# A change to a kernel

A Trainium2 kernel in Tile. Each change is traced through the code before it is run; then its result is given, and at the end why.

## The inputs

From the reference program:

~~~python
kernel_name = 'mk_prb_d1_jaxref_r4_92c536'
~~~

The reference program's inputs, by name, type and shape:

~~~text
L0_attn_x: float32 [4, 1024, 256]
L0_attn_W_qkv: float32 [256, 768]
L0_attn_b_qkv: float32 [768]
L0_attn_W_out: float32 [256, 256]
L0_attn_b_out: float32 [256]
L0_ffn_w_gate: float32 [16, 256]
L0_ffn_w1_e: float32 [16, 128, 256]
L0_ffn_w3_e: float32 [16, 128, 256]
L0_ffn_w2_e: float32 [16, 256, 128]
L0_ffn_w1_s: float32 [256, 256]
L0_ffn_w3_s: float32 [256, 256]
L0_ffn_w2_s: float32 [256, 256]
~~~

## The kernel

This version passes the check below. Parts that the changes do not touch are left out, as marked.

~~~python
from contextlib import ExitStack
import concourse.bass as bass
import concourse.tile as tile
from concourse import mybir
from concourse.masks import make_identity
from concourse._compat import with_exitstack
F32 = mybir.dt.float32
I32 = mybir.dt.int32
AF = mybir.ActivationFunctionType
ALU = mybir.AluOpType
AX = mybir.AxisListType
PSUM = bass.MemoryType.PSUM
P = 128
B, T, C = 4, 1024, 256
H, DH = 16, 16
NC_ = C // P
TT = T // P
NT = B * TT
NG = H // 4
E, F = 16, 128
FS = 256
G, EG = 4, 4
TOPK_G, TOPK = 2, 4
VS = DH + 1
VW = H * VS + 16
HALF = 512
QT = 4
SL = 256
R = SL // P
PAIRS = (NT * P * TOPK // P + E - 1 + R - 1) // R
TILES = PAIRS * R
SLOTS = TILES * P
WE = 2 * NC_ * F + C
STEPS = B * NG * 2 * TT
PROJECT = 29
ROUTE_FROM = 9
PUT_FROM = 33
TILES_FROM = 98
SHARED = ((10, 36),)
GET_AHEAD = 3
FILL_FROM, FILLS = 9, 8
FFN_AHEAD = 3
# ... lines 43 to 61 left out
):
    nc = tc.nc
    xf = x.rearrange("b t c -> (b t) c")
    outf = out.rearrange("b t c -> (b t) c")
    keep = ctx.enter_context(tc.tile_pool(name="keep", bufs=1))
    dram = ctx.enter_context(tc.tile_pool(name="dram", bufs=1, space=bass.MemoryType.DRAM))
    banks = ctx.enter_context(tc.tile_pool(name="banks", bufs=8, space=PSUM))
    k = Kit(tc, banks)
    k.ident = keep.tile([P, P], F32, name="ident")
    make_identity(nc, k.ident)
    power = keep.tile([P, QT], F32, name="power")
    nc.gpsimd.memset(power, -0.5)
    k.slot_i = keep.tile([P, NT, TOPK], I32, name="slot_i")
    k.wk = keep.tile([P, NT, TOPK], F32, name="wk")
    k.tile_e = keep.tile([P, TILES], I32, name="tile_e")
    wqkv_sb = keep.tile([P, NC_, 3 * C + E], F32, name="wqkv_sb")
    bqk_sb = keep.tile([P, 2 * C], F32, name="bqk_sb")
    bv_sb = keep.tile([P, NC_], F32, name="bv_sb")
    wout_sb = keep.tile([P, NC_, C], F32, name="wout_sb")
    cos_sb = keep.tile([P, TT, DH], F32, name="cos_sb")
    sin_sb = keep.tile([P, TT, DH], F32, name="sin_sb")
    k.bo_sb = keep.tile([P, C], F32, name="bo_sb")
    k.w1s_sb = keep.tile([P, NC_, FS], F32, name="w1s_sb")
    k.w3s_sb = keep.tile([P, NC_, FS], F32, name="w3s_sb")
    k.w2s_sb = keep.tile([P, FS // P, C], F32, name="w2s_sb")
    k.xnd = dram.tile([NT * P, C], F32, name="xnd")
    k.xnTd = dram.tile([B, P, NC_, T], F32, name="xnTd")
    k.xs = dram.tile([SLOTS, C], F32, name="xs")
    k.ys = dram.tile([SLOTS, C], F32, name="ys")
    k.we = dram.tile([E * P, WE], F32, name="we")
    k.acc = dram.tile([NT * P, C], F32, name="acc")
    k.xf, k.outf = xf, outf
    att = Attention(ctx, k, wqkv_sb, bqk_sb, bv_sb, wout_sb, cos_sb, sin_sb)
    k.xnTp = ctx.enter_context(tc.tile_pool(name="xnTp", bufs=2))
    xnT = {}
    rt = tc.tile_pool(name="rt", bufs=1, side="right")
    rt_pool = rt.__enter__()
    logits = rt_pool.tile([P, NT, E], F32, name="logits", tag="logits")
    ff = ctx.enter_context(tc.tile_pool(name="ff", bufs=2))
    norm = Norm(k, att, ff, keep, logits, power)
    att.logits = logits
    wg_sb = wqkv_sb[:, :, 3 * C :]
    nc.scalar.dma_start(out=wg_sb, in_=w_gate.rearrange("(c p) e -> p c e", p=P))
    wg2 = keep.tile([P, NC_, 2, E], F32, name="wg2")
# ... lines 106 to 117 left out
    att.xnT = xnT = norm.xnT
# ... lines 119 to 150 left out
    def weights():
        nc.scalar.dma_start(out=k.w1s_sb, in_=w1s.rearrange("(c p) f -> p c f", p=P))
        nc.scalar.dma_start(out=k.w3s_sb, in_=w3s.rearrange("(c p) f -> p c f", p=P))
        nc.scalar.dma_start(out=k.w2s_sb, in_=w2s.rearrange("(c p) h -> p c h", p=P))
        k.sp(wout_sb, w_out.rearrange("(c p) f -> p c f", p=P))
    def fill(n):
        if n == 0:
            k.zero = ff.tile([P, QT, C], F32, name="zero", tag="st")
            nc.gpsimd.memset(k.zero, 0.0)
        i0, i1 = n * PAIRS // FILLS, (n + 1) * PAIRS // FILLS
        ins = nc.scalar.dma_start(
            out=k.xs[i0 * SL : i1 * SL, :].rearrange("(i p r) c -> p i (r c)", p=P, r=R),
            in_=k.zero[:, :R, :].rearrange("p r c -> p (r c)").unsqueeze(1).to_broadcast(
                [P, i1 - i0, R * C]
            ),
        )
        tc.keep_in_program_order(ins)
    k.at_step = {1: weights}
# ... lines 169 to 171 left out
    def line_up(n):
        if n < 2 * NC_:
            i, c = divmod(n, NC_)
            w = (w1, w3)[i][c * P : (c + 1) * P, :].rearrange("p (e f) -> p e f", f=F)
            to = of_e[:, :, n * F : (n + 1) * F]
        else:
            w = w2.rearrange("p (e f) -> p e f", f=C)
            to = of_e[:, :, 2 * NC_ * F :]
        nc.scalar.dma_start(out=to, in_=w)
    for n in range(5):
        k.at_step[FILL_FROM + 2 * FILLS + 3 * n] = lambda n=n: line_up(n)
    beside = Beside(k, xnT, ff)
    routing_tensor = []
    routing = route(k, rt_pool, logits, routing_tensor)
    shared = beside.shared_units()
    n_put = NT * TOPK
    done = {"shared": 0}
    tiles, ex = None, None
    def pieces(step):
        nonlocal tiles
        now = norm.pieces(step, att.own(step))
        while routing_tensor:
            now.append(routing_tensor.pop(0))
        due = 0
        if SHARED[0][0] <= step:
            due = min(SHARED[0][1], 1 + (step - SHARED[0][0]) * 3 // 7)
        if tiles is not None and not tiles:
            due = min(len(shared), SHARED[0][1] + (step - TILES_FROM - PAIRS) * 2 // 5)
        while done["shared"] < due:
            now.append(shared[done["shared"]])
            done["shared"] += 1
        if step == TILES_FROM:
            tiles = beside.expert_units(ex.enter_context(ex_pool()))
        if tiles:
            now.append(tiles.pop(0))
            if not tiles:
                done["tiles"] = step
        return now
    def ex_pool():
        return tc.tile_pool(name="ex", bufs=2, side="right")
    def advance():
        nonlocal routing
        if routing is not None and next(routing, "end") == "end":
            routing = None
            rt.__exit__(None, None, None)
    ex = ExitStack()
    now = pieces(0)
    for step in range(STEPS):
        beside.tick()
        norm.moves(step)
        if step in k.at_step:
# ... lines 223 to 230 left out
        if step > done.get("tiles", STEPS):
            if beside.got == 0:
                ex.close()
                beside.rows = att.rows = ctx.enter_context(
                    tc.tile_pool(name="gp", bufs=4, side="right")
# ... lines 236 to 239 left out
        att.step(now, bool(then) and (step + 1 > 6 or step + 1 in norm.gates), bits)
        now = then
    beside.flush()
    att.last_steps()
class Kit:
    def __init__(self, tc, banks):
        self.tc, self.nc, self.banks = tc, tc.nc, banks
        self.last_sp = self.last_exp = None
        self.ranking = self.slots_known = False
        self.summed = 0
    def pe(self, ins):
        self.tc.keep_in_program_order(ins)
    def bank(self, shape, name):
        return self.banks.tile(shape, F32, name=name, tag="b")
    def sp(self, out, in_):
        ins = self.nc.sync.dma_start(out=out, in_=in_)
        self.tc.keep_in_program_order(ins)
        self.last_sp = ins.ins
    def paced(self, ins):
        self.tc.add_manual_dep(
            ins,
            self.pace.name,
            mybir.DependencyInfo(mybir.DependencyClass.Sync, mybir.DependencyReason.DATA),
            reason="pace",
        )
    def rows(self, dram, t, n):
        return dram[t * P : (t + n) * P, :].rearrange("(t p) c -> p t c", p=P)
class Norm:
    def __init__(self, k, att, ff, keep, logits, power):
        self.k, self.nc, self.att, self.ff = k, k.nc, att, ff
        self.logits, self.power = logits, power
        self.gates = {3: (2, 3, 4, 5), 5: (6, 7)}
        self.less = keep.tile([P, NT], F32, name="less")
        self.sq = keep.tile([P, NT], F32, name="sq")
        self.x4, self.xnT, self.part, self.lg = {}, {}, {}, {}
        self.mv, self.rstd, self.off, self.scaled = {}, {}, {}, None
    def load(self, q):
        k, att = self.k, self.att
        if q < 2:
            self.x4[q] = att.one.tile([P, QT, C], F32, name=f"x4_{q}", tag=("oc", "acc")[q])
        elif q < 6:
            of = att.qT if q < 4 else att.kT
            if q % 2 == 0:
                of[1, 0] = att.three.tile(
# ... lines 284 to 286 left out
        else:
            self.x4[q] = self.ff.tile([P, QT, C], F32, name=f"x4_{q}", tag="st")
        k.sp(self.x4[q], k.rows(k.xf, q * QT, QT))
    def stats(self, q):
        nc, ff = self.nc, self.ff
        mv = self.mv[q] = ff.tile([P, QT, 2], F32, name=f"mv_{q}", tag="mv", bufs=5)
        out = []
        for i in range(QT):
            st = ff.tile([P, nc.vector.BN_STATS_DIM], F32, name=f"st_{q}_{i}", tag="bn", bufs=4)
            out.append(lambda i=i, st=st: nc.vector.bn_stats(out=st, in_=self.x4[q][:, i, :]))
            out.append(lambda i=i, st=st: nc.vector.bn_aggr(out=mv[:, i, :], in_=st))
        return out
    def power_of(self, q):
        nc, ff, mv = self.nc, self.ff, self.mv[q]
        rstd = self.rstd[q] = ff.tile([P, QT], F32, name=f"rstd_{q}", tag="rstd", bufs=8)
        keep = self.k.tc.keep_in_program_order
        keep(nc.gpsimd.tensor_scalar_add(mv[:, :, 1], mv[:, :, 1], 1e-5))
        keep(nc.gpsimd.tensor_tensor(rstd, mv[:, :, 1], self.power, ALU.pow))
    def stats_later(self):
        nc, ff = self.nc, self.ff
        other = [
            self.att.pes.tile([P, HALF], F32, name=f"other_{i}", tag="es")[:, j * C : (j + 1) * C]
# ... lines 309 to 313 left out
        def total(q, i):
            n = q * QT + i
            keep(nc.scalar.activation(
                other[n % 2], self.x4[q][:, i, :], AF.Identity, accum_out=self.less[:, n : n + 1]
            ))
        def square(q, i):
            n = q * QT + i
            keep(nc.scalar.activation(
                other[2 + n % 2], self.x4[q][:, i, :], AF.Square,
                bias=self.less[:, n : n + 1], accum_out=self.sq[:, n : n + 1],
            ))
        def mean(q):
            less = self.less[:, q * QT : (q + 1) * QT]
            keep(nc.gpsimd.tensor_scalar_mul(less, less, -1.0 / C))
        def power(q):
            if q < first:
                self.power_of(q)
                off = self.off[q] = ff.tile([P, QT], F32, name=f"off_{q}", tag="off", bufs=6)
# ... lines 332 to 337 left out
            rstd = self.rstd[q] = ff.tile([P, QT], F32, name=f"rstd_{q}", tag="rstd", bufs=8)
            keep(nc.gpsimd.tensor_tensor(rstd, sq, self.power, ALU.pow))
            off = self.off[q] = ff.tile([P, QT], F32, name=f"off_{q}", tag="off", bufs=6)
            keep(nc.gpsimd.tensor_tensor(off, self.less[:, at], rstd, ALU.mult))
        first, last = 5, NT // QT
# ... lines 343 to 352 left out
        return out, on_vector, powers
    def first(self, q):
        nc = self.nc
        for op in self.stats(q):
            if self.scaled is None:
                op()
            else:
                with self.k.tc.issue_after(self.scaled):
                    op()
        self.power_of(q)
        for i in range(QT):
            x = self.x4[q][:, i, :]
            self.scaled = nc.vector.tensor_scalar(
                x, x, self.mv[q][:, i, 0:1], self.rstd[q][:, i : i + 1], ALU.subtract, ALU.mult
            ).ins
    def scale(self, q):
        nc = self.nc
        for i in range(QT):
            x = self.x4[q][:, i, :]
            scale = nc.scalar.activation(
                x, x, AF.Identity,
                bias=self.off[q][:, i : i + 1], scale=self.rstd[q][:, i : i + 1],
            )
            if q < 4:
                self.k.tc.keep_in_program_order(scale)
    def store(self, q):
        k = self.k
        k.sp(k.rows(k.xnd, q * QT, QT), self.x4[q])
    def turn(self, q, pair):
        nc, k = self.nc, self.k
        b, hf = divmod(q, 2)
        if hf == 0 and pair == 0 and b < 2:
            self.xnT[b] = k.xnTp.tile([P, NC_, T], F32, name=f"xnT_{b}", tag="xnT")
        if pair == 0:
            if b < 2:
                self.part[q] = self.xnT[b][:, :, hf * HALF : (hf + 1) * HALF]
            else:
                self.part[q] = self.att.one.tile(
# ... lines 391 to 404 left out
    def gate(self, qs):
        nc, k = self.nc, self.k
        ps = k.bank([P, HALF], f"pg_{qs[0]}")
        for c in range(NC_):
            for j in range(4):
                k.pe(
                    nc.tensor.matmul(
                        ps[32 * j : 32 * j + 32, :],
                        lhsT=self.wg2[:, c, :],
                        rhs=self.part[qs[j % len(qs)]][:, c, :],
                        start=(c == 0), stop=(c == NC_ - 1),
                    )
                )
        lg = self.ff.tile([P, R, C], F32, name=f"lg_{qs[0]}", tag="y", bufs=3)
        self.lg[qs] = lg.rearrange("p r c -> p (r c)")
        nc.scalar.copy(self.lg[qs], ps)
    def logits_of(self, qs):
        nc, k = self.nc, self.k
        ps = k.bank([P, QT, 4, 32], f"plg_{qs[0]}")
# ... lines 424 to 436 left out
    def moves(self, step):
        k = self.k
        q = step + 3
        if q < NT // QT:
            with k.tc.issue_after(k.last_exp or k.pace):
                self.scale(q)
        if step + 2 < NT // QT:
            self.store(step + 2)
        if 4 <= step + 1 < NT // QT:
            b, hf = divmod(step + 1, 2)
            k.sp(k.xnTd[b][:, :, hf * HALF : (hf + 1) * HALF], self.part[step + 1])
    def pieces(self, step, own):
        out = []
        if step + 2 < NT // QT:
            out += [lambda: self.turn(step + 2, 0), lambda: self.turn(step + 2, 1)]
        if own:
            out.append(own.pop(0))
        if step in self.gates:
            out.append(lambda: self.gate(self.gates[step]))
        if step - 1 in self.gates:
            out.append(lambda: self.logits_of(self.gates[step - 1]))
        return out + own
def route(k, one, logits, tensor):
# ... lines 460 to 463 left out
    def tile_(shape, name, tag=None, bufs=None):
        return one.tile(shape, F32, name=name, tag=tag or name, bufs=bufs)
    with k.tc.issue_after(k.rotary):
        before = tile_([P, P], "before")
# ... lines 468 to 474 left out
        step_i = one.tile([P, ns], I32, name="step_i")
# ... lines 476 to 478 left out
        tile_i = one.tile([P, TILES], I32, name="tile_i")
# ... lines 480 to 492 left out
    late = tile_([P, NT + shift, E], "late")
# ... lines 494 to 518 left out
    def rank(dst, vals, m, tag, eng):
        for d in range(1, m):
            ge = tile_([P, NT, m - d], f"ge_{tag}_{d}", tag="ge", bufs=2)
            nc.vector.tensor_tensor(ge, vals[:, :, : m - d], vals[:, :, d:], ALU.is_ge)
            eng.tensor_tensor(dst[:, :, d:], dst[:, :, d:], ge, ALU.add)
            eng.tensor_tensor(dst[:, :, : m - d], dst[:, :, : m - d], ge, ALU.subtract)
            yield
# ... lines 526 to 532 left out
    def each(a):
        return a.rearrange("p t g -> p (t g)").unsqueeze(2).to_broadcast([P, n, EG])
# ... lines 535 to 553 left out
    def by_tile():
        ps = k.bank([P, nb, P], "per_ps")
        for b in range(nb):
            k.pe(
                nc.tensor.matmul(
                    ps[:, b, :], lhsT=flat[:, b * P : (b + 1) * P], rhs=ones, start=True, stop=True
                )
            )
        nc.scalar.copy(per, ps)
        tensor.append(add_up)
    def add_up():
        ps = k.bank([P, NT, E], "ahead")
# ... lines 566 to 599 left out
    shape = [P, E, ns]
# ... lines 601 to 619 left out
    part = tile_([P, E, E], "part", tag="ge", bufs=2)
# ... lines 621 to 625 left out
    nc.vector.tensor_single_scalar(frm, frm, float(P), op=ALU.mult)
# ... lines 627 to 629 left out
    def take(vals, dst):
        for i in range(TOPK):
            of = tile_([P, NT, E], f"of_{i}", tag="ge", bufs=2)
            nc.vector.scalar_tensor_tensor(of, rk, float(i), vals, ALU.is_equal, ALU.mult)
            yield
            nc.vector.tensor_reduce(out=dst[:, :, i], in_=of, axis=AX.X, op=ALU.add)
            yield
# ... lines 637 to 658 left out
    yield
    nc.vector.tensor_tensor(wk, wk, wsum.unsqueeze(2).to_broadcast([P, NT, TOPK]), ALU.mult)
class Beside:
    def __init__(self, k, xnT, ff):
        self.k, self.nc, self.tc, self.xnT, self.ff = k, k.nc, k.tc, xnT, ff
        self.rows4, self.held, self.later = {}, [], []
        self.got = self.put_next = 0
        self.back = {1}
        self.yg = self.sum = None
    def tick(self):
        due, self.later = self.later, []
        for f in due:
            f()
    def flush(self):
        while self.later or self.held:
            if self.held:
                self.add()
            self.tick()
    def hidden(self, xT, ws, tag):
        nc, k = self.nc, self.k
        ph = k.bank([P, 2, SL], f"ph_{tag}")
        share = SL // len(ws)
        for n in range(2):
            for r, w in enumerate(ws):
                at = slice(r * share, (r + 1) * share)
                for c in range(NC_):
                    k.pe(
                        nc.tensor.matmul(
                            ph[:, n, at], lhsT=w[n][:, c, :], rhs=xT[:, c, at],
                            start=(c == 0), stop=(c == NC_ - 1),
                        )
                    )
        th = self.ff.tile([P, SL], F32, name=f"th_{tag}", tag="th")
        nc.scalar.activation(th, ph[:, 0, :], AF.Tanh, scale=0.5)
        nc.vector.scalar_tensor_tensor(th, th, 1.0, ph[:, 0, :], ALU.add, ALU.mult)
        gu = self.ff.tile([P, SL], F32, name=f"gu_{tag}", tag="gu", bufs=3)
        nc.vector.tensor_tensor(gu, th, ph[:, 1, :], ALU.mult)
        return gu
    def shared_units(self):
        units = []
        for blk in range(NT * P // SL):
            units += self.shared_block(blk)
        return units
    def shared_block(self, blk):
        k, nc = self.k, self.nc
        b, at = divmod(blk * SL, T)
        st = {"gu": []}
        def first(c):
            def run():
                if c == 0:
                    st["x"] = self.ff.tile([P, R, C], F32, name=f"xb_{blk}", tag="y", bufs=3)
                    k.sp(st["x"], k.rows(k.xf, blk * R, R))
                    nc.gpsimd.tensor_tensor(
                        st["x"], st["x"], k.bo_sb.unsqueeze(1).to_broadcast([P, R, C]), ALU.add
                    )
                if at == 0 and c == 0:
                    self.want(b)
                fs = slice(c * P, (c + 1) * P)
                st["gu"].append(
                    self.hidden(
                        self.xnT[b][:, :, at : at + SL],
                        [(k.w1s_sb[:, :, fs], k.w3s_sb[:, :, fs])], f"s{blk}_{c}",
                    )
                )
            return run
        def last():
            po = k.bank([P, R, C], f"pso_{blk}")
            for r in range(R):
                for c in range(FS // P):
                    k.pe(
                        nc.tensor.matmul(
                            po[:, r, :],
                            lhsT=st["gu"][c][:, r * P : (r + 1) * P],
                            rhs=k.w2s_sb[:, c, :],
                            start=(c == 0), stop=(c == FS // P - 1),
                        )
                    )
            nc.vector.scalar_tensor_tensor(st["x"], po, 0.5, st["x"], ALU.mult, ALU.add)
            self.later.append(lambda: k.sp(k.rows(k.acc, blk * R, R), st["x"]))
        return [first(0), first(1), last]
    def want(self, b):
        for n in range(1, B):
            if n not in self.back and n <= b + 1:
                self.reload(n)
    def reload(self, b):
        k = self.k
        self.back.add(b)
        self.xnT[b] = k.xnTp.tile([P, NC_, T], F32, name=f"xnTb_{b}", tag="xnT")
        k.sp(self.xnT[b], k.xnTd[b])
    def fetch(self, q):
        k = self.k
        self.rows4[q] = self.ff.tile([P, QT, C], F32, name=f"rows_{q}", tag="st")
        k.sp(self.rows4[q], k.rows(k.xnd, q * QT, QT))
# ... lines 752 to 771 left out
    def expert_units(self, ex):
        k, nc, tc = self.k, self.nc, self.tc
        got, xTs, gus = {}, {}, {}
        def load(i):
            with tc.issue_after(k.last_sp):
                xg = ex.tile([P, R, C], F32, name=f"xg_{i}", tag="xg")
# ... lines 778 to 780 left out
                w = ex.tile([P, R, WE], F32, name=f"w_{i}", tag="w", bufs=3)
# ... lines 782 to 787 left out
        def turn(i):
            xg = got[i][0]
            pt = k.bank([P, NC_, R, P], f"ext_{i}")
            for c in range(NC_):
                for r in range(R):
                    k.pe(nc.tensor.transpose(pt[:, c, r, :], xg[:, r, c * P : (c + 1) * P], k.ident))
            xT = self.ff.tile([P, QT, C], F32, name=f"xT_{i}", tag="st")
            xTs[i] = xT[:, :NC_, :]
            nc.scalar.copy(xTs[i], pt.rearrange("p c r n -> p c (r n)"))
        def outer(i):
# ... lines 798 to 805 left out
            y = self.ff.tile([P, R, C], F32, name=f"y_{i}", tag="y", bufs=3)
# ... lines 807 to 812 left out
        def gate_and_up(i):
            gu = 2 * NC_ * F
            return [
                got[i][1][:, r, :gu].rearrange("p (n c f) -> n p c f", n=2, c=NC_) for r in range(R)
            ]
        def pair_of(i):
            def run():
                if i == 0:
                    for n in range(FFN_AHEAD - 1):
                        load(n)
                    turn(0)
                if i:
                    outer(i - 1)
                if i + FFN_AHEAD - 1 < PAIRS:
                    load(i + FFN_AHEAD - 1)
                if i + 1 < PAIRS:
                    turn(i + 1)
                gus[i] = self.hidden(xTs[i], gate_and_up(i), f"r{i}")
            return run
        return [pair_of(i) for i in range(PAIRS)] + [lambda: outer(PAIRS - 1)]
    def get(self):
        k, nc, tc = self.k, self.nc, self.tc
        if self.got == NT * TOPK:
            return
        t, kk = divmod(self.got, TOPK)
        self.got += 1
        if kk == 0:
            self.yg = self.rows.tile([P, TOPK, C], F32, name=f"yg_{t}", tag="yg", bufs=3)
            self.sum = self.rows.tile([P, 1, C], F32, name=f"sum_{t}", tag="sum")
            k.sp(self.sum, k.rows(k.acc, t, 1))
        get = nc.gpsimd.indirect_dma_start(
            out=self.yg[:, kk, :],
            out_offset=None,
            in_=k.ys,
            in_offset=bass.IndirectOffsetOnAxis(ap=k.slot_i[:, t, kk : kk + 1], axis=0),
        )
        k.paced(get.ins)
        self.held.append((t, kk, self.yg, self.sum))
    def add(self):
        k, nc = self.k, self.nc
        if len(self.held) <= GET_AHEAD and self.got < NT * TOPK:
# ... lines 854 to 860 left out
        if kk == TOPK - 1:
            to = k.acc if t >= NT - TT else k.outf
            def store():
                k.sp(k.rows(to, t, 1), sm)
                k.summed = t + 1
            self.later.append(store)
class Attention:
    def __init__(self, ctx, k, wqkv_sb, bqk_sb, bv_sb, wout_sb, cos_sb, sin_sb):
        tc = k.tc
        nc = self.nc = k.nc
        self.k = k
        self.wqkv_sb, self.bqk_sb, self.bv_sb, self.wout_sb = wqkv_sb, bqk_sb, bv_sb, wout_sb
        self.cos_sb, self.sin_sb = cos_sb, sin_sb
        one = self.one = ctx.enter_context(tc.tile_pool(name="at1", bufs=1))
        self.two = ctx.enter_context(tc.tile_pool(name="at2", bufs=2))
        self.three = ctx.enter_context(tc.tile_pool(name="at3", bufs=3))
        self.pes = ctx.enter_context(tc.tile_pool(name="at_e", bufs=10))
        self.pads = []
        for i in range(2):
            pad = one.tile([P, 2 * H, 32], F32, name=f"pad_{i}")
            nc.gpsimd.memset(pad, 0.0)
            nc.gpsimd.memset(pad[:, H:, DH : DH + 1], 1.0)
            self.pads.append(pad)
        self.mxs = []
        for i in range(3):
            mx = one.tile([P, 4, 4, 32], F32, name=f"mx_{i}")
            nc.gpsimd.memset(mx, 0.0)
            self.mxs.append(
                (mx[:, :, :, DH : DH + 1], one.tile([P, 4, 4, 1], F32, name=f"mx2_{i}"), mx)
            )
        self.mx_at = 0
        self.qT, self.kT, self.vv, self.q2, self.mx_of, self.o_tok = {}, {}, {}, {}, {}, {}
        self.av, self.accs, self.stores = {}, {}, []
        self.groups = [(b, g) for b in range(B) for g in range(NG)]
        self.at = 0
        self.late, self.then = [], []
    def project_unit(self, b, t):
        self.product(b, t)
        self.rotate(b, t)
    def product(self, b, t):
        nc, k = self.nc, self.k
        if t == 0:
            for gp in range(2):
                if (b, gp) in self.qT:
                    continue
                self.qT[b, gp] = self.three.tile([P, 2, T], F32, name=f"qT_{b}_{gp}", tag="qT")
                self.kT[b, gp] = self.three.tile([P, 2, T], F32, name=f"kT_{b}_{gp}", tag="kT")
            self.vv[b] = self.two.tile([P, TT, VW], F32, name=f"vv_{b}", tag="vv")
            ones = self.vv[b][:, :, : H * VS].rearrange("p t (h d) -> p t h d", d=VS)
            nc.gpsimd.memset(ones[:, :, :, DH:], 1.0)
            nc.gpsimd.memset(self.vv[b][:, :, H * VS :], 1.0)
        n0 = t * P
        ps = [k.bank([P, HALF], f"pqk_{b}_{t}"), k.bank([P, C + E], f"pv_{b}_{t}")]
        for half, w in ((0, HALF), (1, C if b else C + E)):
            for c in range(NC_):
                k.pe(
                    nc.tensor.matmul(
                        ps[half][:, :w],
                        lhsT=self.xnT[b][:, c, n0 : n0 + P],
                        rhs=self.wqkv_sb[:, c, half * HALF : half * HALF + w],
                        start=(c == 0),
                        stop=(c == NC_ - 1),
                    )
                )
        if b == 0:
            qk, rot = [
                self.pes.tile([P, HALF], F32, name=f"{n}_{b}_{t}", tag="es").rearrange(
                    "p (h d) -> p h d", d=DH
                )
                for n in ("qk", "rot")
            ]
        else:
            qk, rot = [
                self.two.tile([P, 2 * H, DH], F32, name=f"{n}_{b}_{t}", tag=n, bufs=1)
                for n in ("qk", "rot")
            ]
        k.added = nc.vector.tensor_tensor(
            qk.rearrange("p h d -> p (h d)"), ps[0], self.bqk_sb, ALU.add
        ).ins
        nc.scalar.copy(
            self.vv[b][:, t, : H * VS].rearrange("p (h d) -> p h d", d=VS)[:, :, :DH],
            ps[1][:, :C].rearrange("p (h d) -> p h d", d=DH),
        )
        if b == 0:
            nc.scalar.copy(self.logits[:, t, :], ps[1][:, C:])
        self.qk = qk, rot
    def rotate(self, b, t):
        nc, (qk, rot) = self.nc, self.qk
        hd = DH // 2
        eng = nc.vector if b == 0 and t % 2 == 0 else nc.gpsimd
        pad = self.pads[t % 2]
        for d0, s0 in ((0, hd), (hd, 0)):
            eng.tensor_tensor(
                rot[:, :, d0 : d0 + hd],
                qk[:, :, s0 : s0 + hd],
                self.sin_sb[:, t, d0 : d0 + hd].unsqueeze(1).to_broadcast([P, 2 * H, hd]),
                ALU.mult,
            )
        eng.tensor_tensor(
            qk, qk, self.cos_sb[:, t, :].unsqueeze(1).to_broadcast([P, 2 * H, DH]), ALU.mult
        )
        self.k.rotary = eng.tensor_tensor(pad[:, :, :DH], qk, rot, ALU.add).ins
    def fold(self):
        nc, k = self.nc, self.k
        ps = k.bank([P, C], "pbv")
        same = self.two.tile([P, NC_, P], F32, name="bv_same", tag="rot", bufs=1)
# ... lines 967 to 975 left out
    def turn_unit(self, b, t):
        nc, k = self.nc, self.k
        pad = self.pads[t % 2]
        ks = slice(t * P, (t + 1) * P)
        for dst, g0 in ((self.qT, 0), (self.kT, NG)):
            pt = k.bank([P, NG, P], f"ptr_{b}_{t}_{g0}")
            for g in range(NG):
                h = 4 * (g0 + g)
                k.pe(
                    nc.tensor.transpose(
                        pt[:, g, :], pad[:, h : h + 4, :].rearrange("p h d -> p (h d)"), k.ident
                    )
                )
            for gp in range(2):
                copy = nc.scalar.copy(dst[b, gp][:, :, ks], pt[:, 2 * gp : 2 * gp + 2, :])
                if b == 0:
                    k.tc.keep_in_program_order(copy)
    def max_one(self, b, g, s, j):
        nc, k = self.nc, self.k
        qt, hf = divmod(s, 2)
        if (b, g, qt // 4) not in self.mx_of:
            self.mx_of[b, g, qt // 4] = self.mxs[self.mx_at % 3]
            self.mx_at += 1
        ps = k.bank([P, HALF], f"pm_{b}_{g}_{s}_{j}")
        rows = slice(32 * j, 32 * j + 32)
        k.pe(
            nc.tensor.matmul(
                ps,
                lhsT=self.qT[b, g // 2][rows, g % 2, qt * P : (qt + 1) * P],
                rhs=self.kT[b, g // 2][rows, g % 2, hf * HALF : (hf + 1) * HALF],
                start=True,
                stop=True,
            )
        )
        k.pace = nc.vector.tensor_reduce(
            out=self.mx_of[b, g, qt // 4][hf][:, qt % 4, j, :],
            in_=ps,
            axis=AX.X,
            op=ALU.max,
        ).ins
    def max_off(self, b, g, qh):
        nc, k = self.nc, self.k
        first, second, mx = self.mx_of[b, g, qh]
        nc.vector.tensor_tensor(first, first, second, ALU.max)
        ps = k.bank([P, HALF], f"pmt_{b}_{g}_{qh}")
# ... lines 1021 to 1026 left out
        self.q2[b, g, qh] = self.three.tile([P, HALF], F32, name=f"q2_{b}_{g}_{qh}", tag="q2")
# ... lines 1028 to 1033 left out
    def exp_one(self, b, g, s, j):
        nc, k = self.nc, self.k
        qh, kc = divmod(s, TT)
        ps = k.bank([P, HALF], f"ps_{b}_{g}_{s}_{j}")
        rows = slice(32 * j, 32 * j + 32)
# ... lines 1039 to 1047 left out
        e = self.pes.tile([P, HALF], F32, name=f"es_{b}_{g}_{s}_{j}", tag="es")
        k.last_exp = nc.scalar.activation(e, ps, AF.Exp, scale=DH**-0.5).ins
        return e
    def av_part(self, half):
        nc, k = self.nc, self.k
        b, g, s, es, part = self.late[0]
        qh, kc = divmod(s, TT)
        if kc == 0 and part == 0:
            self.av[b, g, qh] = k.bank([P, HALF], f"av_{b}_{g}_{qh}")
        av = self.av[b, g, qh]
        cols = slice(0, HALF) if half == 2 else slice(half * SL, (half + 1) * SL)
        for j in range(4):
            h = 4 * g + j
            k.pe(
                nc.tensor.matmul(
                    av[32 * j : 32 * j + 32, cols],
                    lhsT=self.vv[b][:, kc, h * VS : h * VS + 32],
                    rhs=es[j][:, cols],
                    start=(kc == 0),
                    stop=(kc == TT - 1 and half > 0),
                )
            )
        self.late[0][4] += 1 + half // 2
        if self.late[0][4] < 2:
            return
        self.late.pop(0)
        if kc == TT - 1:
            oT = self.one.tile([P, HALF], F32, name=f"oT_{b}_{g}_{qh}", tag="oT")
            nc.scalar.copy(oT, av)
            self.then.append(lambda: self.normalise(b, g, qh, oT))
    def normalise(self, b, g, qh, oT):
        nc, k = self.nc, self.k
        if (b, qh) not in self.o_tok:
            self.o_tok[b, qh] = self.one.tile([P, 4, C], F32, name=f"ot_{b}_{qh}", tag=f"ot{qh}")
        ps = k.bank([P, 4, 4, 32], f"po_{b}_{g}_{qh}")
# ... lines 1083 to 1088 left out
        rd = self.two.tile([P, 4, 4], F32, name=f"rd_{b}_{g}_{qh}", tag="rd")
        nc.vector.reciprocal(rd, ps[:, :, :, DH])
        nc.vector.tensor_tensor(
            self.o_tok[b, qh][:, :, g * 64 : (g + 1) * 64].rearrange("p i (j d) -> p i j d", j=4),
            ps[:, :, :, :DH],
            rd.unsqueeze(3).to_broadcast([P, 4, 4, DH]),
            ALU.mult,
        )
    def fetch_acc(self, b, qh):
        k = self.k
        t1 = b * TT + qh * 4 + 4
        assert b + 1 < B or k.summed >= t1
        if b + 1 < B or qh == 0:
            self.accs[b, qh] = self.one.tile([P, 4, C], F32, name=f"acc_{b}_{qh}", tag="acc")
        else:
            self.accs[b, qh] = self.rows.tile([P, 4, C], F32, name=f"acc_{b}_{qh}", bufs=1)
        k.sp(self.accs[b, qh], k.rows(k.acc, b * TT + qh * 4, 4))
    def finish(self, b, qh):
        nc, k = self.nc, self.k
        oc = self.one.tile([P, NC_, 4, P], F32, name=f"oc_{b}_{qh}", tag="oc")
        def turn():
            for c in range(NC_):
                pt = k.bank([P, 4, P], f"pf_{b}_{qh}_{c}")
                for i in range(4):
                    k.pe(
                        nc.tensor.transpose(
                            pt[:, i, :], self.o_tok[b, qh][:, i, c * P : (c + 1) * P], k.ident
                        )
                    )
                nc.scalar.copy(oc[:, c], pt)
        def product():
            acc = self.accs[b, qh]
            for pr in range(2):
                py = k.bank([P, 2, C], f"py_{b}_{qh}_{pr}")
                for i in range(2):
                    for c in range(NC_):
                        k.pe(
                            nc.tensor.matmul(
                                py[:, i, :],
                                lhsT=oc[:, c, 2 * pr + i, :],
                                rhs=self.wout_sb[:, c, :],
                                start=(c == 0),
                                stop=(c == NC_ - 1),
                            )
                        )
                part = acc[:, 2 * pr : 2 * pr + 2, :]
                nc.vector.tensor_tensor(part, part, py, ALU.add)
            to = k.outf if b == B - 1 else k.acc
            self.stores.append(lambda: k.sp(k.rows(to, b * TT + qh * 4, 4), acc))
        return turn, product
    def max_round(self, b, g, s):
        for j in range(4):
            self.max_one(b, g, s, j)
    def projects(self, at):
        b, r = divmod(at + B * NG * 2 * TT - PROJECT, NG * 2 * TT)
        b -= B - 1
        return (b, r // 2) if b < B and b > 0 and r < 2 * TT and r % 2 == 0 else None
    def own(self, at):
        n, s = divmod(at, 2 * TT)
        b, g = self.groups[n]
        out = []
        if n == 0 and s < 7:
            for r in (s,) if s < 6 else (6, 7):
                out.append(lambda r=r: self.max_round(b, g, TT + r))
        if at == 9:
            out.append(self.fold)
        if s == (7 if n == 0 else 2):
            out.append(lambda: self.max_off(b, g, 1))
        if s == 10 and n + 1 < len(self.groups):
            out.append(lambda: self.max_off(*self.groups[n + 1], 0))
        if s % 8 == 3 and at > 3:
            out.append(lambda: self.then.pop(0)())
        if self.projects(at):
            out.append(lambda: self.project_unit(*self.projects(at)))
        if self.projects(at - 3):
            out.append(lambda: self.turn_unit(*self.projects(at - 3)))
        if g == 0 and b > 0 and s == 5:
            self.parts = self.finish(b - 1, 1)
            out.append(self.parts[0])
        last = 13 if b + 1 < B else 14
        if g == NG - 1 and s == last:
            self.parts = self.finish(b, 0)
            out.append(self.parts[0])
        if g == 0 and b > 0 and s == 6 or g == NG - 1 and s == last + 1:
            out.append(self.parts[1])
        return out
    def step(self, units, more, bits):
        k = self.k
        n, s = divmod(self.at, 2 * TT)
        self.at += 1
        b, g = self.groups[n]
        nxt = self.groups[n + 1] if n + 1 < len(self.groups) else None
        while self.stores:
            self.stores.pop(0)()
        bits, n_bits, hooks = list(bits), len(bits), 0
        def hook(ins):
            nonlocal hooks
            k.pace = ins
            hooks += 1
            with k.tc.issue_after(ins):
                while bits and 4 * (n_bits - len(bits)) < n_bits * hooks:
                    bits.pop(0)()
        def between():
            for unit in units:
                unit()
            if self.late and self.late[0][4]:
                self.av_part(1)
        es = [None] * 4
        for first in range(2):
            for j in range(4):
                if nxt is None:
                    if first == 0:
                        es[j] = self.exp_one(b, g, s, j)
                        hook(k.last_exp)
                elif j % 2 == first:
                    es[j] = self.exp_one(b, g, s, j)
                else:
                    self.max_one(*nxt, s, j)
                    hook(k.pace)
            if first == 0:
                between()
        if self.late:
            whole = more or nxt is None or self.late[0][2] % TT == 0
            self.av_part(2 if whole else 0)
        self.late.append([b, g, s, es, 0])
        if g == NG - 1:
            if s == (7 if b + 1 < B else 12):
                self.fetch_acc(b, 0)
            if s == 15 and b + 1 < B:
                self.fetch_acc(b, 1)
    def last_steps(self):
        b = B - 1
        self.fetch_acc(b, 1)
        while self.late:
            self.av_part(1 if self.late[0][4] else 2)
        while self.stores:
            self.stores.pop(0)()
        while self.then:
            self.then.pop(0)()
        for turn_or_product in self.finish(b, 1):
            turn_or_product()
        while self.stores:
            self.stores.pop(0)()
def _rope_tables():
    import numpy as np
    d = np.arange(0, DH, 2, dtype=np.float32) / np.float32(DH)
    inv = (np.float32(1.0) / np.power(np.float32(10000.0), d)).astype(np.float32)
    f = np.arange(T, dtype=np.float32)[:, None] * inv[None, :]
    c, s = np.cos(f), np.sin(f)
    return (
        np.concatenate([c, c], axis=1).astype(np.float32),
        np.concatenate([-s, s], axis=1).astype(np.float32),
    )
def kernel(**inputs):
# ... lines 1243 to 1245 left out
    def a(name):
        return np.asarray(inputs["L0_" + name])
# ... lines 1248 to 1266 left out
    for name, v in given.items():
        v = np.ascontiguousarray(v)
        arrays[f"in_{name}_dram"] = v
        args.append(
            nc.dram_tensor(
# ... lines 1272 to 1274 left out
    args.append(nc.dram_tensor("out_0_dram", (B, T, C), F32, kind="ExternalOutput").ap())
# ... lines 1276 to 1280 left out
~~~

## The check

Each version is built for the chip and then run in the instruction-level simulator with its race detector on. The run must end, and the outputs must be finite and agree with the reference within bounds. A version can fail by a data race, a semaphore race, a deadlock, NaN or inf, wrong values, a read of memory that it has not written, or a refusal by the build. The simulator fills memory that was never written with NaN and refuses most reads of bytes that still belong to an earlier tile. Tile gives a tile its slot at its first write; tiles of one tag take their slots in the order in which the code first writes them, while other ready work may be reordered; a deadlock over slots is found when the kernel is built.

## Change 1, to the kernel above

~~~diff
--- before.py
+++ after.py
@@ -36,7 +36,9 @@
 ROUTE_FROM = 9
 PUT_FROM = 33
 TILES_FROM = 98
-SHARED = ((10, 36),)
+SHARED_FROM = 10
+SHARED_STEPS = 56
+RELOAD_AT = 110
 GET_AHEAD = 3
 FILL_FROM, FILLS = 9, 8
 FFN_AHEAD = 3
@@ -185,6 +187,7 @@
     routing = route(k, rt_pool, logits, routing_tensor)
     shared = beside.shared_units()
     n_put = NT * TOPK
+    k.at_step[RELOAD_AT] = lambda: beside.reload(B - 1)
     done = {"shared": 0}
     tiles, ex = None, None
     def pieces(step):
@@ -192,15 +195,18 @@
         now = norm.pieces(step, att.own(step))
         while routing_tensor:
             now.append(routing_tensor.pop(0))
-        due = 0
-        if SHARED[0][0] <= step:
-            due = min(SHARED[0][1], 1 + (step - SHARED[0][0]) * 3 // 7)
-        if tiles is not None and not tiles:
-            due = min(len(shared), SHARED[0][1] + (step - TILES_FROM - PAIRS) * 2 // 5)
-        while done["shared"] < due:
-            now.append(shared[done["shared"]])
+        n, first = done["shared"], len(shared) // 2
+        if tiles is None and SHARED_FROM <= step < TILES_FROM and n < first:
+            late = n < (step - SHARED_FROM + 1) * first // (TILES_FROM - SHARED_FROM - 1)
+        elif tiles is not None and not tiles and n < len(shared):
+            late = n - first < (step - TILES_FROM - PAIRS) * first // SHARED_STEPS
+        else:
+            late = None
+        if late or late is not None and not now:
+            now.append(shared[n])
             done["shared"] += 1
         if step == TILES_FROM:
+            assert done["shared"] == first
             tiles = beside.expert_units(ex.enter_context(ex_pool()))
         if tiles:
             now.append(tiles.pop(0))
@@ -662,7 +668,7 @@
     def __init__(self, k, xnT, ff):
         self.k, self.nc, self.tc, self.xnT, self.ff = k, k.nc, k.tc, xnT, ff
         self.rows4, self.held, self.later = {}, [], []
-        self.got = self.put_next = 0
+        self.got = self.put_next = self.stored = 0
         self.back = {1}
         self.yg = self.sum = None
     def tick(self):
@@ -703,7 +709,19 @@
         k, nc = self.k, self.nc
         b, at = divmod(blk * SL, T)
         st = {"gu": []}
-        def first(c):
+        def half(c, n):
+            ph = k.bank([P, SL], f"ph_s{blk}_{c}_{n}")
+            w = (k.w1s_sb, k.w3s_sb)[n]
+            for i in range(NC_):
+                k.pe(
+                    nc.tensor.matmul(
+                        ph, lhsT=w[:, i, c * P : (c + 1) * P],
+                        rhs=self.xnT[b][:, i, at : at + SL],
+                        start=(i == 0), stop=(i == NC_ - 1),
+                    )
+                )
+            return ph
+        def gate(c):
             def run():
                 if c == 0:
                     st["x"] = self.ff.tile([P, R, C], F32, name=f"xb_{blk}", tag="y", bufs=3)
@@ -713,32 +731,40 @@
                     )
                 if at == 0 and c == 0:
                     self.want(b)
-                fs = slice(c * P, (c + 1) * P)
-                st["gu"].append(
-                    self.hidden(
-                        self.xnT[b][:, :, at : at + SL],
-                        [(k.w1s_sb[:, :, fs], k.w3s_sb[:, :, fs])], f"s{blk}_{c}",
-                    )
-                )
+                ph = half(c, 0)
+                th = st["th"] = self.ff.tile([P, SL], F32, name=f"th_s{blk}_{c}", tag="th")
+                nc.scalar.activation(th, ph, AF.Tanh, scale=0.5)
+                nc.vector.scalar_tensor_tensor(th, th, 1.0, ph, ALU.add, ALU.mult)
             return run
-        def last():
-            po = k.bank([P, R, C], f"pso_{blk}")
-            for r in range(R):
+        def up(c):
+            def run():
+                ph = half(c, 1)
+                gu = self.ff.tile([P, SL], F32, name=f"gu_s{blk}_{c}", tag="gu", bufs=3)
+                nc.vector.tensor_tensor(gu, st["th"], ph, ALU.mult)
+                st["gu"].append(gu)
+            return run
+        def last(r):
+            def run():
+                po = k.bank([P, C], f"pso_{blk}_{r}")
                 for c in range(FS // P):
                     k.pe(
                         nc.tensor.matmul(
-                            po[:, r, :],
-                            lhsT=st["gu"][c][:, r * P : (r + 1) * P],
-                            rhs=k.w2s_sb[:, c, :],
+                            po, lhsT=st["gu"][c][:, r * P : (r + 1) * P], rhs=k.w2s_sb[:, c, :],
                             start=(c == 0), stop=(c == FS // P - 1),
                         )
                     )
-            nc.vector.scalar_tensor_tensor(st["x"], po, 0.5, st["x"], ALU.mult, ALU.add)
-            self.later.append(lambda: k.sp(k.rows(k.acc, blk * R, R), st["x"]))
-        return [first(0), first(1), last]
+                x = st["x"][:, r, :]
+                nc.vector.scalar_tensor_tensor(x, po, 0.5, x, ALU.mult, ALU.add)
+                if r == R - 1:
+                    self.later.append(store)
+            return run
+        def store():
+            k.sp(k.rows(k.acc, blk * R, R), st["x"])
+            self.stored = blk + 1
+        return [gate(0), up(0), gate(1), up(1)] + [last(r) for r in range(R)]
     def want(self, b):
         for n in range(1, B):
-            if n not in self.back and n <= b + 1:
+            if n not in self.back and n <= min(b + 1, B - 2):
                 self.reload(n)
     def reload(self, b):
         k = self.k
@@ -837,6 +863,7 @@
         t, kk = divmod(self.got, TOPK)
         self.got += 1
         if kk == 0:
+            assert self.stored * R > t
             self.yg = self.rows.tile([P, TOPK, C], F32, name=f"yg_{t}", tag="yg", bufs=3)
             self.sum = self.rows.tile([P, 1, C], F32, name=f"sum_{t}", tag="sum")
             k.sp(self.sum, k.rows(k.acc, t, 1))
@@ -890,15 +917,15 @@
             )
         self.mx_at = 0
         self.qT, self.kT, self.vv, self.q2, self.mx_of, self.o_tok = {}, {}, {}, {}, {}, {}
-        self.av, self.accs, self.stores = {}, {}, []
+        self.av, self.accs, self.stores, self.parts = {}, {}, [], []
         self.groups = [(b, g) for b in range(B) for g in range(NG)]
         self.at = 0
         self.late, self.then = [], []
-    def project_unit(self, b, t):
-        self.product(b, t)
-        self.rotate(b, t)
-    def product(self, b, t):
+    def product(self, b, t, parts=(0, 1)):
         nc, k = self.nc, self.k
+        if parts == (1,):
+            self.product_v(b, t)
+            return
         if t == 0:
             for gp in range(2):
                 if (b, gp) in self.qT:
@@ -909,19 +936,11 @@
             ones = self.vv[b][:, :, : H * VS].rearrange("p t (h d) -> p t h d", d=VS)
             nc.gpsimd.memset(ones[:, :, :, DH:], 1.0)
             nc.gpsimd.memset(self.vv[b][:, :, H * VS :], 1.0)
-        n0 = t * P
-        ps = [k.bank([P, HALF], f"pqk_{b}_{t}"), k.bank([P, C + E], f"pv_{b}_{t}")]
-        for half, w in ((0, HALF), (1, C if b else C + E)):
-            for c in range(NC_):
-                k.pe(
-                    nc.tensor.matmul(
-                        ps[half][:, :w],
-                        lhsT=self.xnT[b][:, c, n0 : n0 + P],
-                        rhs=self.wqkv_sb[:, c, half * HALF : half * HALF + w],
-                        start=(c == 0),
-                        stop=(c == NC_ - 1),
-                    )
-                )
+        pqk = k.bank([P, HALF], f"pqk_{b}_{t}")
+        self.weigh(pqk, b, t, 0)
+        if 1 in parts:
+            pv = k.bank([P, C + E], f"pv_{b}_{t}")
+            self.weigh(pv, b, t, HALF)
         if b == 0:
             qk, rot = [
                 self.pes.tile([P, HALF], F32, name=f"{n}_{b}_{t}", tag="es").rearrange(
@@ -935,15 +954,36 @@
                 for n in ("qk", "rot")
             ]
         k.added = nc.vector.tensor_tensor(
-            qk.rearrange("p h d -> p (h d)"), ps[0], self.bqk_sb, ALU.add
+            qk.rearrange("p h d -> p (h d)"), pqk, self.bqk_sb, ALU.add
         ).ins
+        self.qk = qk, rot
+        if 1 in parts:
+            self.keep_v(b, t, pv)
+    def weigh(self, ps, b, t, at):
+        nc, k = self.nc, self.k
+        w = ps.shape[-1]
+        for c in range(NC_):
+            k.pe(
+                nc.tensor.matmul(
+                    ps,
+                    lhsT=self.xnT[b][:, c, t * P : (t + 1) * P],
+                    rhs=self.wqkv_sb[:, c, at : at + w],
+                    start=(c == 0),
+                    stop=(c == NC_ - 1),
+                )
+            )
+    def product_v(self, b, t):
+        pv = self.k.bank([P, C], f"pv_{b}_{t}")
+        self.weigh(pv, b, t, HALF)
+        self.keep_v(b, t, pv)
+    def keep_v(self, b, t, pv):
+        nc = self.nc
         nc.scalar.copy(
             self.vv[b][:, t, : H * VS].rearrange("p (h d) -> p h d", d=VS)[:, :, :DH],
-            ps[1][:, :C].rearrange("p (h d) -> p h d", d=DH),
+            pv[:, :C].rearrange("p (h d) -> p h d", d=DH),
         )
         if b == 0:
-            nc.scalar.copy(self.logits[:, t, :], ps[1][:, C:])
-        self.qk = qk, rot
+            nc.scalar.copy(self.logits[:, t, :], pv[:, C:])
     def rotate(self, b, t):
         nc, (qk, rot) = self.nc, self.qk
         hd = DH // 2
@@ -1116,26 +1156,21 @@
                         )
                     )
                 nc.scalar.copy(oc[:, c], pt)
-        def product():
-            acc = self.accs[b, qh]
-            for pr in range(2):
-                py = k.bank([P, 2, C], f"py_{b}_{qh}_{pr}")
-                for i in range(2):
-                    for c in range(NC_):
-                        k.pe(
-                            nc.tensor.matmul(
-                                py[:, i, :],
-                                lhsT=oc[:, c, 2 * pr + i, :],
-                                rhs=self.wout_sb[:, c, :],
-                                start=(c == 0),
-                                stop=(c == NC_ - 1),
-                            )
-                        )
-                part = acc[:, 2 * pr : 2 * pr + 2, :]
-                nc.vector.tensor_tensor(part, part, py, ALU.add)
-            to = k.outf if b == B - 1 else k.acc
-            self.stores.append(lambda: k.sp(k.rows(to, b * TT + qh * 4, 4), acc))
-        return turn, product
+        acc = self.accs[b, qh]
+        def product(i):
+            py = k.bank([P, C], f"py_{b}_{qh}_{i}")
+            for c in range(NC_):
+                k.pe(
+                    nc.tensor.matmul(
+                        py, lhsT=oc[:, c, i, :], rhs=self.wout_sb[:, c, :],
+                        start=(c == 0), stop=(c == NC_ - 1),
+                    )
+                )
+            nc.vector.tensor_tensor(acc[:, i, :], acc[:, i, :], py, ALU.add)
+            if i == 3:
+                to = k.outf if b == B - 1 else k.acc
+                self.stores.append(lambda: k.sp(k.rows(to, b * TT + qh * 4, 4), acc))
+        return [turn] + [lambda i=i: product(i) for i in range(4)]
     def max_round(self, b, g, s):
         for j in range(4):
             self.max_one(b, g, s, j)
@@ -1159,18 +1194,23 @@
         if s % 8 == 3 and at > 3:
             out.append(lambda: self.then.pop(0)())
         if self.projects(at):
-            out.append(lambda: self.project_unit(*self.projects(at)))
+            b1, t1 = self.projects(at)
+            out.append(lambda: self.product(b1, t1, (0,)))
+            out.append(lambda: self.rotate(b1, t1))
+        if self.projects(at - 1):
+            out.append(lambda: self.product(*self.projects(at - 1), (1,)))
         if self.projects(at - 3):
             out.append(lambda: self.turn_unit(*self.projects(at - 3)))
         if g == 0 and b > 0 and s == 5:
             self.parts = self.finish(b - 1, 1)
-            out.append(self.parts[0])
         last = 13 if b + 1 < B else 14
         if g == NG - 1 and s == last:
             self.parts = self.finish(b, 0)
-            out.append(self.parts[0])
-        if g == 0 and b > 0 and s == 6 or g == NG - 1 and s == last + 1:
-            out.append(self.parts[1])
+        if self.parts:
+            out.append(self.parts.pop(0))
+        if at == STEPS - 1:
+            out += self.parts
+            self.parts = []
         return out
     def step(self, units, more, bits):
         k = self.k
@@ -1211,11 +1251,10 @@
             whole = more or nxt is None or self.late[0][2] % TT == 0
             self.av_part(2 if whole else 0)
         self.late.append([b, g, s, es, 0])
-        if g == NG - 1:
-            if s == (7 if b + 1 < B else 12):
-                self.fetch_acc(b, 0)
-            if s == 15 and b + 1 < B:
-                self.fetch_acc(b, 1)
+        if g == NG - 1 and s == (7 if b + 1 < B else 12):
+            self.fetch_acc(b, 0)
+        if g == 0 and b > 0 and s == 3:
+            self.fetch_acc(b - 1, 1)
     def last_steps(self):
         b = B - 1
         self.fetch_acc(b, 1)
@@ -1225,8 +1264,8 @@
             self.stores.pop(0)()
         while self.then:
             self.then.pop(0)()
-        for turn_or_product in self.finish(b, 1):
-            turn_or_product()
+        for part in self.finish(b, 1):
+            part()
         while self.stores:
             self.stores.pop(0)()
 def _rope_tables():
~~~

### Trace

1. The hunks in order.
   - Constants: `SHARED` becomes `SHARED_FROM` 10, `SHARED_STEPS` 56 and `RELOAD_AT` 110.
   - `k.at_step[110]` reloads `xnT[3]`.
   - `pieces`: at most one shared unit per step, half before step 98 and half after the expert tiles.
   - `Beside`: a `stored` counter. A shared block becomes six units (gate, up, gate, up, last, last), with tags `th`, `gu`, `y` and PSUM tiles [128,256].
   - `want` is capped at batch 2, and `get` asserts on `stored`.
   - `product` is split into q/k and v through `weigh`, `product_v` and `keep_v`.
   - `finish` returns five parts and binds `acc` early. `own` pops one part per step.
   - `fetch_acc(b, 1)` moves from s=15 of group 3 to s=3 of the next batch, and `last_steps` loops over the parts.

2. Counts. STEPS = 4·4·2·8 = 256 and PAIRS = (128+15+1)//2 = 72. `expert_units` returns 73 units, popped at steps 98 to 170. There are 16 shared blocks of six units, so 96 units and `first` = 48. A block holds two token tiles.

3. Does `assert done["shared"] == first` hold at step 98? The target is (step-9)*48//87: 0 at step 10, 25 at step 55, and 48 at step 96. It rises by at most one per step, so one unit per step keeps up. `n < first` caps it at 48, so the assert holds.

4. PSUM and tags of the split units. Each `half` writes one [128,256] fp32 tile, 1 KiB per partition, within one bank, with `start` on i=0. `th` is written by `gate(c)` and read by `up(c)`, with no other `th` tile between them because shared and expert units never overlap. Two `gu` tiles per block fit in three slots. The `y` tile `st["x"]` lives through six units and its store, and its successor takes another slot. No cycle appears here.

5. `xnT`, two slots. `want(1)`, at block 4, loads batch 2 over batch 0; blocks 0–3 have been written by then. Projection of batch 1 ran at steps 29–44 from its own slot. The reload at 110 takes batch 1's slot, and blocks 4–7 end by step 96. Batch 3 is first projected at 157. In order.

6. `product`. With parts (0,), `pqk` and `self.qk` are made and the v product is not; `rotate` follows in the same step, and `product_v` follows a step later. `weigh` takes its width from the tile: 512, 272 for batch 0, 256 otherwise, with columns starting at 0 or 512. All fit `wqkv_sb`'s 784 columns. Callers for batch 0 are in left-out lines.

7. `finish` now evaluates `self.accs[b, qh]` at the call. The text passes `now = then` and computes `pieces(0)` ahead, so `own(at)` appears to run one iteration early. For s=5 it runs in iteration s=4, after the fetch at the end of s=3. For s=13 the fetch is at s=7; for batch 3, s=14 follows the fetch at s=12. The keys exist. Five parts run at s=13, 14, 15, 0, 1, and the store flushes at s=2, before the next `acc` fetch at s=3. In batch 3, step 255 appends the remaining parts. This closes.

8. Who writes `k.acc` before each `fetch_acc`? Only the shared `store` gives those rows their first value for batches 0–2; `get` and the attention store come later.
   - (0,0) at step 55 needs blocks 0,1, 12 units; the target is 25.
   - (0,1) at step 67 needs 24 units; the target is 32.
   - (1,0) at step 119 and (1,1) at 131 need blocks 4–7, all done by 96.

9. (2,0): group index 11, s=7, is step 176+7 = 183. It reads tiles 16–19, so blocks 8 and 9 must be stored. That is 12 units of the second half, plus one `tick` for `self.later`. The second-half target is (step-170)*48//56. A unit is also added when `now` is empty, so each step needs `own`:
   - 171: `then.pop` and a projection; target 0, not late; count 0.
   - 172: `product_v` and `turn_unit`; target 1; count 1.
   - 173: empty; target 2; count 2.
   - 174: `turn_unit`; target 3; count 3.
   - 175, 176, 177: empty; targets 4, 5, 6; count 6.
   - 178: `max_off` present; target 8*48//56 = 6, not late; count 6.
   - 179: `then.pop`; target 7; count 7.
   - 180 to 183: targets 8, 9, 10, 11; count 11.

   Any routing work in `now` could only make an idle step non-empty, never add a unit.

10. Unit 12, `last(1)` of block 9, therefore runs at step 184, and `tick` issues its store at step 185. `self.fetch_acc(b, 0)` is written at the end of step 183. Rows of tiles 18 and 19 have no writer before it in program order. Tile orders the later store after this read, so it is no race; the read sees unwritten DRAM.

11. Check with (2,1): g=0, b=3, s=3 is step 195, and it needs 24 units. From 11 at step 183, at one per step, at most 23 are done by 195. Block 11 is also unstored. The replaced schedule had 36 three-unit items, blocks 0–11, before step 98, so these rows were formerly ready.

12. Where does the value go? `nc.vector.tensor_tensor(acc[:, i, :], acc[:, i, :], py, ALU.add)` adds to these rows. The store puts them into `k.acc` after block 9's store has landed, and `get` later loads `sum` from those rows for `k.outf`. The new `assert self.stored * R > t` guards only `get`; the assert in `fetch_acc` passes at once for b+1 < B. The pace of `get` is in left-out lines and does not alter this.

13. Weighing. Banks, slots, early binding and reloads close. The certain fault is `fetch_acc(2, 0)` reading tiles 18–19 before block 9 is stored, repeated by `fetch_acc(2, 1)`. DRAM never written holds NaN in the simulator, so the forecast is NaN. A report as an unwritten read is the nearest alternative.

Verdict before the run: it produces NaN or inf (chance of passing: 5 in 100).

### Result

The version produced NaN or inf.

~~~text
NonfiniteError: acc_88 has 65536 nan elements, 50%
~~~

## Trying a fix

Step 9 found this fault: `acc_88` is the DRAM tile `k.acc`, read by `fetch_acc(2, 0)`, and the 65536 NaN elements, 50% of 128·4·256, are tiles 18 and 19. The repair must also cover step 11's `fetch_acc(2, 1)`, so 72 units belong before `TILES_FROM`.

~~~diff
--- before.py
+++ after.py
@@ -196,5 +196,5 @@
         while routing_tensor:
             now.append(routing_tensor.pop(0))
-        n, first = done["shared"], len(shared) // 2
+        n, first = done["shared"], len(shared) * 3 // 4
         if tiles is None and SHARED_FROM <= step < TILES_FROM and n < first:
             late = n < (step - SHARED_FROM + 1) * first // (TILES_FROM - SHARED_FROM - 1)
~~~

Now `first` is 72. The target (step-9)*72//87 rises by at most one per step and reaches 72 at step 96, so the assert holds and blocks 0 to 11 are stored before steps 183 and 195. Batch 2 is loaded from block 4 on. The last 24 units run at steps 171 to 194. The left-out pace of `get` is the main risk: the batch 2 stores now come a few steps later than in the passing kernel. Chance of passing: 85 in 100.

The patched version passed the check.

The pass confirms that rows of `k.acc` fetched too early caused the NaN. It does not test `first` apart from the later pace, and the patched version was not run on a chip. The patch cures the fault and gives up the even split. "so 72 units belong before `TILES_FROM`" is false: one unit at every step from 171 gives 12 by 182 and 24 by 194, just enough, so the later pace could be mended instead.

## Why change 1 failed

A fetch must be written after the store that first fills its rows: Tile orders accesses to the same rows as the program writes them and cannot put a later store before a read of those rows. The rule comes from the code; NaN fill is the checker's. The kernel before the change had blocks 0–11 done before step 98, which protected both fetches of batch 2. That the reported read is the fetch of (2,0) is likely, since it comes first; the message does not say, and by the count half of the rows that `fetch_acc(2, 1)` reads were unwritten too.

A chip, not run, would also give wrong output by the code: the attention store at step 194 overwrites block 9's contribution with sums built on stale rows.

The trace in hindsight. The forecast was right. Step 9's count and step 10's store at 185 decided it; recounting gives the same values. Step 11 has a wrong phrase: "36 three-unit items". It was 36 units, three per block, hence the twelve blocks it goes on to name. Its second fault is real too by the count. The patched version lacks it: the target reaches 72 at step 96, so blocks 0–11 are stored before either fetch of batch 2. Step 7's early evaluation of `pieces` rested on left-out lines. `NonfiniteError` settles step 13's doubt: the run reported NaN, not an unwritten read.

To carry over. When a change spreads or delays units that first write a DRAM buffer, count for every later fetch the step at which the last store it needs is issued, not only for the fetch that the change guards with an assert.
